# A change to a kernel

A Trainium2 kernel in raw Bass. Each change is traced through the code before it is run; then its result is given, and at the end why.

## The inputs

From the reference program:

~~~python
kernel_name = 'mk_adaln_d1_jaxref_r8_e8f9ed'
~~~

The reference program's inputs, by name, type and shape:

~~~text
L0_attn_x: float32 [8, 256, 128]
L0_attn_W_qkv: float32 [384, 128]
L0_attn_W_o: float32 [128, 128]
L0_ffn_W1: float32 [128, 512]
L0_ffn_b1: float32 [512]
L0_ffn_W2: float32 [512, 128]
L0_ffn_b2: float32 [128]
L0_ffn_ln_gamma: float32 [128]
L0_ffn_ln_beta: float32 [128]
L0_ffn_Wr: float32 [128, 8]
L0_ffn_br: float32 [8]
L0_c: float32 [8, 128]
L0_wmod: float32 [128, 768]
~~~

## The kernel

This version passes the check below. Parts that the changes do not touch are left out, as marked.

~~~python
from contextlib import ExitStack
import math
import numpy as np
import concourse.bass as bass
from concourse import mybir
F32 = mybir.dt.float32
BF16 = mybir.dt.bfloat16
U32 = mybir.dt.uint32
ALU = mybir.AluOpType
ACT = mybir.ActivationFunctionType
AX = mybir.AxisListType
P = 128
B, S, D = 8, 256, 128
NH, HD = 16, 8
NBLK = S // P
FF = 512
NC = FF // P
NE = 8
G = 4
HG = NH // G
NPART = 3
R_PROD = NPART * NPART * HD
R_BIAS = 6
R_MAX = 2
R_S = R_PROD + R_BIAS
R_E = R_S + R_MAX
M_LAG, E_LAG = 7, 12
SEL0 = 4
AT_N1, AT_T, AT_QK, AT_SPLIT, AT_LO, AT_V = 0, 1, 2, 3, 4, 4
AT_NMT = M_LAG + G
AT_OT, AT_Y = E_LAG + G + 1, E_LAG + G + 2
NBITS = 31
NEG = -1.0e30
EPS = 1e-5
ROTS = 3
K_STAT = int(P * FF * 0.1 / 2)
K_B1 = int(FF * 0.1 / 2)
K_B2 = int(D * 0.1 / 2)
ROWS_STEP, VEC_STEP, WO_STEP = 2, 3, 8
ROW_DMAS = 4
T_END = AT_Y + G * (B - 1) + 1
LN_STAT_AT = {37: 0, 40: 1, 43: 2}
LN_USE_AT = {39: 0, 41: 1, 44: 2}
LN_NEXT_AT = {40: 0, 42: 1, 45: 2}
W1_STEP, W2_STEP = 35, 42
B1_STEP, B1_USE, B2_STEP, B2_USE = 25, 43, 7, 10
FFN_STEP = E_LAG + B * G
FIRST_STEP = M_LAG + B * G + 1
NF = 4
assert T_END - FFN_STEP - 1 == NC // 2 and SEL0 + NBITS <= W1_STEP and AT_Y + G * 5 < 43
NPAIR = B // 2
POOL_SETS = 12
def adaln_block(nc, x, w_qkv, w_o, w1, b1, w2, b2, gamma, beta, wr, br, c, wmod,
                k_const, q_const, ident_c, mask_c, parts_dram, rows_dram, out):
    with ExitStack() as ctx:
        def sb(name, shape, dt=F32):
            return ctx.enter_context(nc.sbuf_tensor(name, shape, dt))
        def sem(name):
            return ctx.enter_context(nc.semaphore(name))
        x_all = sb("x_all", [P, B, NBLK, D])
        ident = sb("ident", [P, P])
        mask5 = sb("mask5", [P, HG + 1, P], BF16)
        ones_b = sb("ones_b", [P, P], BF16)
        wqkv_in = sb("wqkv_in", [P, 3, D])
        wo_in = sb("wo_in", [P, D])
        wqkT = sb("wqkT", [P, 2, D])
        wvT = sb("wvT", [P, D])
        woT = sb("woT", [P, D])
        woTg = sb("woTg", [P, B, D])
        w1_sb = sb("w1_sb", [P, FF])
        w2_sb = sb("w2_sb", [P, NC, D])
        w1p = sb("w1p", [P, FF])
        w2p = sb("w2p", [P, NC, D])
        w1a = sb("w1a", [P, FF])
        w2a = sb("w2a", [P, FF])
        b1_bc = sb("b1_bc", [P, FF])
        b2_bc = sb("b2_bc", [P, D])
        b2p_bc = sb("b2p_bc", [P, D])
        br_bc = sb("br_bc", [P, NE])
        vecs = sb("vecs", [NC + 3, P])
        cols = sb("cols", [P, NC + 3])
        colsa = sb("colsa", [P, NC + 3])
        b1p = sb("b1p", [P, NC])
        wr_sb = sb("wr_sb", [P, NE])
        wrg = sb("wrg", [P, NE])
        beta_w = sb("beta_w", [P, P])
        gsum = sb("gsum", [P, 2 * NE])
        c_in = sb("c_in", [B, D])
        c_t = sb("c_t", [P, B])
        c_e = sb("c_e", [P, B])
        c_s = sb("c_s", [P, B])
        wmod_sb = sb("wmod_sb", [P, 6 * D])
        modT = sb("modT", [P, 2, B])
        rows = sb("rows", [B, 4, D])
        rowt = sb("rowt", [B, 2, D])
        rows_bc = sb("rows_bc", [P, B, 4, D])
        st1 = sb("st1", [P, B * NBLK, 6])
        mv1 = sb("mv1", [P, B * NBLK, 2])
        ve1 = sb("ve1", [P, B * NBLK])
        rs1 = sb("rs1", [P, B * NBLK])
        mhalf = sb("mhalf", [P, B * NBLK])
        n1 = sb("n1", [P, 2, NBLK, D])
        h1T = sb("h1T", [P, 2, S])
        part8 = sb("part8", [P, 2, 6, S], BF16)
        resid = sb("resid", [P, 2, S])
        Qs = sb("Qs", [R_E, ROTS, NH, S], BF16)
        Ks = sb("Ks", [R_E, ROTS, NH, S], BF16)
        Vx = sb("Vx", [P, 4, NBLK, NH, 32])
        nmax = sb("nmax", [P, 2, NBLK, NH])
        nmT = sb("nmT", [NH, 2, R_MAX, S], BF16)
        PT = sb("PT", [P, 2, 3, HG * P])
        U = sb("U", [P, 2, S])
        rden = sb("rden", [P, NBLK, HG])
        A = sb("A", [P, 2, NBLK, D])
        AT = sb("AT", [P, S])
        msk = sb("msk", [P, 4, FF], BF16)
        cnt = sb("cnt", [P, 4, NC], BF16)
        ktab = sb("ktab", [P, 4])
        cond = sb("cond", [P, 4], U32)
        cur = sb("cur", [P, 4], U32)
        cand = sb("cand", [P, 4], U32)
        nxt = sb("nxt", [P, 4], U32)
        n2 = sb("n2", [P, 4, D])
        h2 = sb("h2", [P, NPAIR, 4, D])
        h2T = sb("h2T", [P, 2, 4 * P])
        mv3 = sb("mv3", [P, B * NBLK, 2])
        ve3 = sb("ve3", [P, B * NBLK])
        rs3 = sb("rs3", [P, B * NBLK])
        lgT = sb("lgT", [NE, 4 * P])
        lg = sb("lg", [P, 4, NE])
        lt = sb("lt", [P, 4, NE])
        ex = sb("ex", [P, 4, NE])
        eul = sb("eul", [P, 4, NE])
        lmax = sb("lmax", [P, 4])
        esum = sb("esum", [P, 4])
        esum1 = sb("esum1", [P, 4])
        pr = sb("pr", [P, 2, 2, 4])
        hid = sb("hid", [P, 2, NC, 4 * P])
        yt = sb("yt", [P, 2, 4, D])
        ob = sb("ob", [P, 2, 4, D])
        b1a = sb("b1a", [P, FF])
        b2a = sb("b2a", [P, D])
        b2t = sb("b2t", [P, D])
        b2m = sb("b2m", [P, 2, P], BF16)
        rmask = hid.rearrange("p a c t -> p (a c t)").bitcast(BF16).rearrange("p (m k c t) -> p m k c t", m=2, k=2, c=NC)[:, 1]
        rtmp = sb("rtmp", [P, NC])
        banks = [ctx.enter_context(nc.psum_tensor(f"bank{i}", [P, 512], F32)) for i in range(8)]
        psS, psE, psO, psU, psQ, psX = banks[0:2], banks[2:4], banks[4], banks[5], banks[6], banks[7]
        x_in = [sem(f"x_in{b}") for b in range(B)]
        names = ["qkvw_in", "c_in", "ident_in", "wmod_in", "vec_in", "w1_in", "w2_in", "const_in", "bc_in",
                 "pool_set", "dve_set", "act_set", "pe_set",
                 "ln_stat", "ln_rstd", "n1_done", "t_done", "h1_done", "qk_done", "v_done", "v_out",
                 "hi_done", "res_done", "mid_done", "split_done", "s_done", "max_done", "nmT_done", "nmhi_done",
# ... lines 154 to 169 left out
        ROT = lambda b: b % ROTS
        def batch_at(t, offset):
            k = t - offset
            return k // G if k >= 0 and k % G == 0 and k // G < B else None
        def lo_at(t):
            return 0 if t == AT_SPLIT else batch_at(t, AT_LO) or None
        def lagged(t, lag):
            k = t - lag
            return (k // G, k % G, k) if 0 <= k < B * G else (None, None, None)
        def sel_bit(t):
            n = t - SEL0
            return n if 0 <= n < NBITS else None
        SETS = {}
        count = 0
        for name, k in (("sil1", 1), ("sil2", 1), ("silu", 1), ("wq", 1), ("wk", 1), ("wv", 1), ("wo", 1), ("sa", 1),
                        ("modT", 1), ("absg", 1), ("maxg", 1), ("sgn", 1), ("sgn2", 1), ("gates", 1), ("cb", 1),
                        ("rows", 1), ("cols", 1), ("wrg", 1), ("beta", 1), ("gs", 1), ("all", 1)):
            count += k
            SETS[name] = count
        @block.sync
        def _(sp):
# ... lines 191 to 193 left out
            for b in range(1, 3):
                sp.dma_start(x_all[:, b], x[b].rearrange("(i p) d -> p i d", p=P)).then_inc(x_in[b], 16)
            sp.dma_start(w1_sb[:, :], w1).then_inc(q["w1_in"], 16)
            sp.dma_start(w2_sb[:, :, :], w2.rearrange("(c p) d -> p c d", p=P)).then_inc(q["w2_in"], 16)
            sp.dma_start(b1_bc[:, :], b1.partition_broadcast(P)).then_inc(q["bc_in"], 16)
            sp.dma_start(b2_bc[:, :], b2.partition_broadcast(P)).then_inc(q["bc_in"], 16)
# ... lines 200 to 204 left out
            def load_rest():
                for b in range(3, B):
                    sp.dma_start(x_all[:, b], x[b].rearrange("(i p) d -> p i d", p=P)).then_inc(x_in[b], 16)
                sp.wait_ge(q["dve_set"], SETS["rows"])
                sp.dma_start(rows_dram, rows[:, :, :]).then_inc(q["rows_out"], 16)
                sp.wait_ge(q["rows_out"], 16)
                for i in range(ROW_DMAS):
                    bs = slice(i * B // ROW_DMAS, (i + 1) * B // ROW_DMAS)
                    sp.dma_start(rows_bc[:, bs].rearrange("p b r d -> p (b r d)"),
                                 rows_dram[bs].rearrange("b r d -> (b r d)").partition_broadcast(P)).then_inc(rows_in[i], 16)
# ... lines 215 to 228 left out
            def mrows(b):
                sp.wait_ge(q["nmlo_done"], b + 1)
                sp.dma_start(Qs[R_S:R_S + 1, ROT(b)], nmT[:, b % 2, 0, :]).then_inc(mrow_in[b % 2], 16)
                sp.dma_start(Qs[R_S + 1:R_E, ROT(b)], nmT[:, b % 2, 1, :]).then_inc(mrow_in[b % 2], 16)
            for t in range(T_END):
                b = batch_at(t, AT_NMT)
                if b is not None:
                    mrows(b)
                b = lo_at(t)
                if b is not None:
                    stack(b)
                    if b == 0:
                        load_rest()
            for p in range(NPAIR - 1):
                sp.wait_ge(q["ob_done"], p + 1)
                sp.dma_start(out[2 * p:2 * p + 2].rearrange("b (i t) d -> t (b i) d", t=P), ob[:, p % 2]).then_inc(stored[p % 2], 16)
            for k in range(2):
                sp.wait_ge(q["ob_done"], NPAIR + k)
                sp.dma_start(out[B - 2 + k].rearrange("(i t) d -> t i d", t=P),
                             ob[:, (NPAIR - 1) % 2, NBLK * k:NBLK * (k + 1)]).then_inc(stored[(NPAIR - 1) % 2], 16)
            sp.wait_ge(stored[0], 16 * 2)
            sp.wait_ge(stored[1], 16 * 3)
        @block.gpsimd
        def _(gp):
            gp.memset(ones_b[:, :], 1.0).then_inc(q["pool_set"], 1)
            gp.memset(mhalf[:, :], -0.5).then_inc(q["pool_set"], 1)
            for i in range(4):
                gp.memset(Vx[:, i], 1.0).then_inc(q["pool_set"], 1)
            gp.memset(beta_w[:, :], 1.0).then_inc(q["pool_set"], 1)
            for col, k in enumerate((K_STAT - 1, P * FF - K_STAT,
                                     2 * (P * FF - K_STAT) - P * FF, 2 * (K_STAT - 1) - P * FF)):
                gp.memset(ktab[:, col:col + 1], float(k)).then_inc(q["pool_set"], 1)
            def rstd(n0, n1_, k):
                gp.wait_ge(q["ln_stat"], k)
                gp.tensor_scalar(ve1[:, n0:n1_], mv1[:, n0:n1_, 1], EPS, None, op0=ALU.add).then_inc(q["pool_self"], 1)
                gp.wait_ge(q["pool_self"], k)
                gp.tensor_tensor(rs1[:, n0:n1_], ve1[:, n0:n1_], mhalf[:, n0:n1_], op=ALU.pow).then_inc(q["ln_rstd"], 1)
            own = [B]
            def deviation(ready, p, ve, mv, rs, done):
                ks = slice(4 * p, 4 * p + 4)
                own[0] += 1
                gp.wait_ge(q[ready], p + 1)
                gp.tensor_scalar(ve[:, ks], mv[:, ks, 1], EPS, None, op0=ALU.add).then_inc(q["pool_self"], 1)
                gp.wait_ge(q["pool_self"], own[0])
                gp.tensor_tensor(rs[:, ks], ve[:, ks], mhalf[:, ks], op=ALU.pow).then_inc(q[done], 1)
            def second_ln(p):
                deviation("ln2_stat", p, ve1, mv1, rs1, "ln2_rstd")
            def router_ln(p):
                deviation("ln3_stat", p, ve3, mv3, rs3, "ln3_rstd")
            def c_exp(p):
                gp.wait_ge(q["logit_done"], p + 1)
                gp.tensor_tensor(ex[:, :, :], eul[:, :, :], lg[:, :, :], op=ALU.pow).then_inc(q["ex_done"], 1)
            gp.memset(eul[:, :, :], math.e).then_inc(q["pool_set"], 1)
            gp.wait_ge(q["pool_set"], POOL_SETS)
            rstd(0, NBLK, 1)
            def rot(a):
                return a.rearrange("r (h t) -> r h t", h=NH).unsqueeze(1).broadcast_to([a.shape[0], ROTS, NH, S])
            gp.dma_start(Qs[R_PROD:R_S], rot(q_const)).then_inc(q["const_in"], 16)
            gp.dma_start(Ks[R_PROD:R_E], rot(k_const)).then_inc(q["const_in"], 16)
            gp.dma_start(mask5[:, :, :], mask_c.rearrange("p (h k) -> p h k", h=HG + 1)).then_inc(q["const_in"], 16)
            for t in range(T_END):
                if sel_bit(t) is not None:
                    n = sel_bit(t)
                    gp.wait_ge(q["cand_done"], n + 1)
                    if n:
                        gp.wait_ge(q["cnt_done"], n)
                    gp.tensor_scalar(msk[:, 1], w2a[:, :], cand[:, 1:2].bitcast(F32), None, op0=ALU.is_lt).then_inc(q["m_pool"], 1)
                k = (t - B1_STEP) // 2
                if (t - B1_STEP) % 2 == 0 and 0 <= k < 2 * NC:
                    gp.wait_ge(q["b1abs_done"], 1)
                    gp.tensor_scalar(rmask[:, k % 2, k // 2], b1a[:, :], colsa[:, k // 2:k // 2 + 1], None,
                                     op0=(ALU.is_gt, ALU.is_lt)[k % 2]).then_inc(q["b1m_done"], 1)
                b = batch_at(t, AT_QK)
                if b is not None and b + 1 < B:
                    rstd(NBLK * (b + 1), NBLK * (b + 2), b + 2)
                b, g, e = lagged(t, E_LAG)
                if b is not None:
                    for j in range(3):
                        gp.wait_ge(q["exp_done"], 3 * e + j + 1)
                        if j == 0:
                            v = PT[:, e % 2, 0].rearrange("p (h q) -> p h q", h=HG)
                        else:
                            v = PT[:, e % 2, j].rearrange("p (h q) -> p h q", h=2)[:, :, 0:P]
                        gp.affine_select(out=v, in_=v, compare_op=ALU.is_ge, fill=0.0, base=0,
                                         pattern=[[0, v.shape[1]], [1, P]], channel_multiplier=-1).then_inc(q["sel_done"], 1)
                if t in LN_STAT_AT:
                    second_ln(LN_STAT_AT[t])
                if t - 1 in LN_NEXT_AT:
                    router_ln(LN_NEXT_AT[t - 1])
                if t == FFN_STEP:
                    c_exp(0)
            second_ln(NPAIR - 1)
            router_ln(NPAIR - 1)
            for p in range(1, NPAIR):
                c_exp(p)
        @block.scalar
        def _(act):
            act.dma_start(ident[:, :], ident_c).then_inc(q["ident_in"], 16)
            act.dma_start(wqkv_in[:, :, :], w_qkv.rearrange("(j p) d -> p j d", p=P)).then_inc(q["qkvw_in"], 16)
            act.dma_start(wo_in[:, :], w_o).then_inc(q["qkvw_in"], 16)
            act.wait_ge(q["pe_set"], 1)
            act.activation(c_e[:, :], psQ[:, 0:B], ACT.Exp, scale=-1.0).then_inc(q["act_set"], 1)
            def exp_unit(t, j):
                b, g, e = lagged(t, E_LAG)
                if b is None:
                    return
                u = 3 * e + j
                act.wait_ge(q["e_done"], u + 1)
                if e >= 2 and j == 0:
                    act.wait_ge(q["pv_done"], e - 1)
                act.activation(PT[:, e % 2, j], psE[u % 2][:, :], ACT.Exp).then_inc(q["exp_done"], 1)
            def sign_mask(n, col, w):
                if n is None:
                    return
                act.wait_ge(q["cand_done"], n + 1)
                if n:
                    act.wait_ge(q["cnt_done"], n)
                act.activation(msk[:, col], w[:, :], ACT.Sign, bias=cand[:, col:col + 1].bitcast(F32),
                               scale=-(1.0 - 2.0 ** -24)).then_inc(q["m_act"], 1)
            def c_act_h(p):
                act.wait_ge(q["h2T_psum"], p + 1)
                if p >= 2:
                    act.wait_ge(q["f1_done"], 4 * 2 * (p - 1))
                    act.wait_ge(q["lgT_done"], p - 1)
                act.activation(h2T[:, p % 2], (psE[1] if p else psX)[:, :], ACT.Copy).then_inc(q["h2T_done"], 1)
            def c_act_l(p):
                act.wait_ge(q["lgT_done"], p + 1)
                if p:
                    act.wait_ge(q["lg_psum"], p)
                act.activation(lgT[:, :], (psE[1] if p else psX)[0:NE, :], ACT.Copy).then_inc(q["lgT_out"], 1)
            def gelus(n):
                p, w = n // 2, n % 2
                for ch in range(NC):
                    act.wait_ge(q["f1_done"], 4 * n + ch + 1)
                    if n >= 2 and ch == 0:
                        act.wait_ge(q["f2_done"], n - 1)
                    if n == 1 and ch == 0:
                        act.wait_ge(q["b1p_done"], 1)
                    bias = b1p[:, ch:ch + 1] if w else cols[:, ch:ch + 1]
                    act.activation(hid[:, n % 2, ch, :], psF[(4 * n + ch) % NF][:, :], ACT.Gelu_apprx_tanh,
                                   bias=bias).then_inc(q["gelu_done"], 1)
            for t in range(T_END):
                n = sel_bit(t)
                if n == 0:
                    act.wait_ge(q["w1_in"], 16)
                    act.activation(w1a[:, :], w1_sb[:, :], ACT.Abs).then_inc(q["act_set"], 1)
                    act.wait_ge(q["w2_in"], 16)
                    act.activation(w2a[:, :], w2_sb.rearrange("p c d -> p (c d)"), ACT.Abs).then_inc(q["act_set"], 1)
                sign_mask(n, 2, w1a)
                b = batch_at(t, AT_NMT)
                if b is not None:
                    act.wait_ge(q["nmT_done"], b + 1)
                    if b >= 2:
                        act.wait_ge(mrow_in[b % 2], 32 * (b // 2))
                    act.activation(nmT[:, b % 2, 0, :], psX[0:NH, 0:S], ACT.Copy).then_inc(q["nmhi_done"], 1)
                b = batch_at(t, AT_OT)
                if b is not None:
                    act.wait_ge(q["at_done"], b + 1)
                    if b:
                        act.wait_ge(q["y_done"], b)
                    act.activation(AT[:, :], psX[:, 0:S], ACT.Copy).then_inc(q["at_out"], 1)
                b = batch_at(t, AT_V)
                if b is not None:
                    act.wait_ge(q["v_done"], b + 1)
                    if b == 0:
                        act.wait_ge(q["pool_set"], POOL_SETS)
                    if b >= 4:
                        act.wait_ge(q["pv_done"], G * (b - 3))
                    act.activation(Vx[:, b % 4, :, :, 0:HD],
                                   psX[:, 0:S].rearrange("p (i h d) -> p i h d", i=NBLK, h=NH),
                                   ACT.Copy).then_inc(q["v_out"], 1)
                sign_mask(n, 3, w2a)
                exp_unit(t, 0)
                exp_unit(t, 1)
                b, g, e = lagged(t, E_LAG + 1)
                if b is not None:
                    act.wait_ge(q["pv_done"], e + 1)
                    if e >= 2:
                        act.wait_ge(q["ut_done"], e - 1)
                    act.activation(U[:, e % 2], psO[:, 0:S], ACT.Copy).then_inc(q["u_done"], 1)
                exp_unit(t, 2)
                b = batch_at(t, AT_T)
                if b is not None:
                    act.wait_ge(q["t_done"], b + 1)
                    if b >= 2:
                        act.wait_ge(q["v_done"], b - 1)
                    if b == 0:
                        act.wait_ge(q["dve_set"], SETS["modT"])
                    act.activation(h1T[:, b % 2], psQ[:, 0:S], ACT.Identity, scale=modT[:, 1, b:b + 1],
                                   bias=modT[:, 0, b:b + 1]).then_inc(q["h1_done"], 1)
                b = batch_at(t, AT_QK)
                if b is not None:
                    act.wait_ge(q["qk_done"], b + 1)
                    if b >= 2:
                        act.wait_ge(part_w[b % 2], 32 * (b // 2))
                    act.activation(part8[:, b % 2, 0:4:3, :], psQ.rearrange("p (a t) -> p a t", a=2),
                                   ACT.Copy).then_inc(q["hi_done"], 1)
                if t == FIRST_STEP:
                    c_act_h(0)
                if t == FIRST_STEP + 1:
                    c_act_l(0)
                if t == FFN_STEP:
                    gelus(0)
            for n in range(1, 2 * NPAIR):
                gelus(n)
                if n % 2 and n // 2 + 1 < NPAIR:
                    c_act_h(n // 2 + 1)
                    c_act_l(n // 2 + 1)
        @block.tensor
        def _(pe):
            mm = nc.tensor.matmul
            tr = nc.tensor.transpose
            pe.wait_ge(q["c_in"], 16)
            pe.wait_ge(q["ident_in"], 16)
            tr(psQ[:, 0:B], c_in[:, :], ident[0:B, 0:B]).then_inc(q["pe_set"], 1)
            pe.wait_ge(q["qkvw_in"], 32)
            for j in range(3):
                tr(psS[0][:, j * P:(j + 1) * P], wqkv_in[:, j, :], ident[:, :])
            tr(psS[0][:, 3 * P:4 * P], wo_in[:, :], ident[:, :]).then_inc(q["pe_set"], 1)
            pe.wait_ge(q["dve_set"], SETS["silu"])
            pe.wait_ge(q["wmod_in"], 16)
            for j in range(2):
                last = mm(psE[0][:, j * B:(j + 1) * B], wmod_sb[:, j * D:(j + 1) * D], c_s[:, :], start=True, stop=True)
            last.then_inc(q["pe_set"], 1)
            mm(psE[1][0:B, 0:512], c_s[:, :], wmod_sb[:, 2 * D:6 * D], start=True, stop=True).then_inc(q["pe_set"], 1)
            def vectors():
                pe.wait_ge(q["vec_in"], 16 * 6)
                tr(psS[1][:, 0:NC + 3], vecs[:, :], ident[0:NC + 3, 0:NC + 3]).then_inc(q["pe_set"], 1)
            def router_sums():
                pe.wait_ge(q["pool_set"], POOL_SETS)
                pe.wait_ge(q["dve_set"], SETS["beta"])
                mm(psO[:, 0:NE], beta_w[:, :], wrg[:, :], start=True, stop=True)
                mm(psO[:, NE:2 * NE], woTg[:, 0, :], wr_sb[:, :], start=True, stop=True).then_inc(q["pe_set"], 1)
            def s_unit(t, j):
                b, g, m = lagged(t, M_LAG)
                if b is None:
                    return
                u, r, bank = 3 * m + j, ROT(b), psS[(3 * m + j) % 2]
                if m == 0 and j == 0:
                    pe.wait_ge(q["const_in"], 16 * 3)
                    pe.wait_ge(q["dve_set"], SETS["all"])
                if g == 0 and j == 0:
                    pe.wait_ge(stack_in[r], 96 * (b // ROTS + 1))
                if u >= 2:
                    pe.wait_ge(q["max_done"], u - 1)
                if j == 0:
                    mm(bank[:, :], mask5[:, HG, :], mask5[:, 0:HG, :].rearrange("p h k -> p (h k)"), start=True, stop=False, skip_group_check=True)
                    for i in range(HG):
                        h = HG * g + i
                        last = mm(bank[:, i * P:(i + 1) * P], Qs[0:R_S, r, h, 0:P], Ks[0:R_S, r, h, 0:P],
                                  start=False, stop=True, skip_group_check=True)
                else:
                    mm(bank.rearrange("p (h k) -> p h k", h=2)[:, :, P:S], mask5[:, HG, :], mask5[:, 0:2, :],
                       start=True, stop=False, skip_group_check=True)
                    for i in range(2):
                        h = HG * g + 2 * (j - 1) + i
                        last = mm(bank[:, i * S:(i + 1) * S], Qs[0:R_S, r, h, P:S], Ks[0:R_S, r, h, :],
                                  start=False, stop=True, skip_group_check=True)
                last.then_inc(q["s_done"], 1)
            def e_unit(t, j):
                b, g, e = lagged(t, E_LAG)
                if b is None:
                    return
                u, r, bank = 3 * e + j, ROT(b), psE[(3 * e + j) % 2]
                if g == 0 and j == 0:
                    pe.wait_ge(mrow_in[b % 2], 32 * (b // 2 + 1))
                if u >= 2:
                    pe.wait_ge(q["exp_done"], u - 1)
                if j == 0:
                    for i in range(HG):
                        h = HG * g + i
                        last = mm(bank[:, i * P:(i + 1) * P], Ks[0:R_E, r, h, P:S], Qs[0:R_E, r, h, P:S],
                                  start=True, stop=True, skip_group_check=True)
                else:
                    for i in range(2):
                        h = HG * g + 2 * (j - 1) + i
                        last = mm(bank[:, i * S:(i + 1) * S], Ks[0:R_E, r, h, 0:P], Qs[0:R_E, r, h, :],
                                  start=True, stop=True, skip_group_check=True)
                last.then_inc(q["e_done"], 1)
            def pv(t):
                b, g, e = lagged(t, E_LAG + 1)
                if b is None:
                    return
                pe.wait_ge(q["sel_done"], 3 * e + 3)
                if g == 0:
                    pe.wait_ge(q["v_out"], b + 1)
                if e:
                    pe.wait_ge(q["u_done"], e)
                pt0 = PT[:, e % 2, 0].rearrange("p (h q) -> p h q", h=HG)
                for i in range(HG):
                    h = HG * g + i
                    mm(psO[32 * i:32 * i + 32, 0:S], Vx[:, b % 4, 0, h, :],
                       PT[:, e % 2, 1 + i // 2, (i % 2) * S:(i % 2 + 1) * S], start=True, stop=False,
                       skip_group_check=True)
                for i in range(HG):
                    h = HG * g + i
                    last = mm(psO[32 * i:32 * i + 32, P:S], Vx[:, b % 4, 1, h, :], pt0[:, i, :],
                              start=False, stop=True, skip_group_check=True)
                last.then_inc(q["pv_done"], 1)
            def ut(t):
                b, g, e = lagged(t, E_LAG + 1)
                if b is None:
                    return
                pe.wait_ge(q["u_done"], e + 1)
                if e:
                    pe.wait_ge(q["a_done"], e)
                for i in range(NBLK):
                    last = tr(psU[:, i * P:(i + 1) * P], U[:, e % 2, i * P:(i + 1) * P], ident[:, :])
                last.then_inc(q["ut_done"], 1)
            free_x = [None]
            def claim_x(reader):
                if free_x[0]:
                    pe.wait_ge(*free_x[0])
                free_x[0] = reader
            def c_pe_h(p):
                pe.wait_ge(q["h2_done"], p + 1)
                if p == 0:
                    claim_x((q["h2T_done"], 1))
                elif p > 1:
                    pe.wait_ge(q["lgT_out"], p)
                for i in range(4):
                    last = tr((psE[1] if p else psX)[:, i * P:(i + 1) * P], h2[:, p, i, :], ident[:, :])
                last.then_inc(q["h2T_psum"], 1)
            def c_pe_l(p):
                pe.wait_ge(q["h2T_done"], p + 1)
                if p == 0:
                    claim_x((q["lgT_out"], 1))
                mm((psE[1] if p else psX)[0:NE, :], wrg[:, :], h2T[:, p % 2], start=True, stop=True).then_inc(q["lgT_done"], 1)
            def c_pe_t(p):
                pe.wait_ge(q["lgT_out"], p + 1)
                claim_x((q["lg_read"], p + 1))
                for i in range(4):
                    last = tr(psX[:, i * NE:(i + 1) * NE], lgT[:, i * P:(i + 1) * P], ident[0:NE, 0:NE])
                last.then_inc(q["lg_psum"], 1)
            def f1(n, chunks=range(NC)):
                p, w = n // 2, n % 2
                wt = w1p if w else w1_sb
                if w == 0:
                    pe.wait_ge(q["h2T_done"], p + 1)
                if n == 1:
                    pe.wait_ge(q["pert_done"], 1)
                for ch in chunks:
                    k = NC * n + ch
                    if k < 2:
                        pe.wait_ge(q["max_done"], 3 * G * B)
                    elif k == 2:
                        pe.wait_ge(q["res_done"], B)
                    elif k == 3:
                        pe.wait_ge(q["exp_done"], 3 * G * B)
                    else:
                        pe.wait_ge(q["gelu_done"], k - NF + 1)
                    mm(psF[k % NF][:, :], wt[:, ch * P:(ch + 1) * P], h2T[:, p % 2], start=True, stop=True).then_inc(q["f1_done"], 1)
            def f2(n):
                p, w = n // 2, n % 2
                wt, bank = (w2p, psU) if w else (w2_sb, psO)
                if p:
                    pe.wait_ge(q["y_read"], n - 1)
                if n == 1:
                    pe.wait_ge(q["pert_done"], 2)
                pe.wait_ge(q["gelu_done"], 4 * (n + 1))
                for i in range(4):
                    if n == 2 * NPAIR - 1 and i == 2:
                        last.then_inc(q["f2_done"], 1)
                        claim_x(None)
                        bank = psX
                    for ch in range(NC):
                        last = mm(bank[:, i * P:(i + 1) * P], hid[:, n % 2, ch, i * P:(i + 1) * P], wt[:, ch, :],
                                  start=(ch == 0), stop=(ch == NC - 1), skip_group_check=True)
                last.then_inc(q["f2_done"], 1)
            def count(n):
                if n is None:
                    return
                claim_x((q["cnt_out"], n + 1))
                pe.wait_ge(q["m_dve"], n + 1)
                pe.wait_ge(q["m_act"], 2 * n + 2)
                pe.wait_ge(q["m_pool"], n + 1)
                for col in range(4):
                    for ch in range(NC):
                        last = mm(psX[:, col * NC + ch:col * NC + ch + 1], msk[:, col, ch * P:(ch + 1) * P],
                                  ones_b[:, 0:1], start=True, stop=True, skip_group_check=True)
                last.then_inc(q["cnt_done"], 1)
            def total(n):
                if n is None:
                    return
                claim_x((q["cond_done"], n + 1))
                for ch in range(NC):
                    last = mm(psX[:, 0:4], ones_b[:, :], cnt[:, :, ch], start=(ch == 0), stop=(ch == NC - 1))
                last.then_inc(q["tot_done"], 1)
            for t in range(T_END):
                n = sel_bit(t)
                if t == B1_USE:
                    pe.wait_ge(q["b1m_done"], 2 * NC)
                    claim_x((q["b1p_done"], 1))
# ... lines 622 to 626 left out
                    last.then_inc(q["b1rank"], 1)
                if t == B2_USE:
                    pe.wait_ge(q["b2m_done"], 1)
                    claim_x((q["b2p_done"], 1))
# ... lines 631 to 669 left out
                if b is not None:
                    pe.wait_ge(q["n1_done"], b + 1)
                    if b == 0:
                        pe.wait_ge(q["dve_set"], SETS["silu"])
                    else:
                        pe.wait_ge(q["res_done"], b)
                    for i in range(NBLK):
# ... lines 677 to 679 left out
                if b is not None:
# ... lines 681 to 683 left out
                    last.then_inc(q["qk_done"], 1)
                if t == VEC_STEP - 1:
                    vectors()
                if t == VEC_STEP:
                    router_sums()
                if t == FIRST_STEP:
# ... lines 690 to 712 left out
        def _(v):
            ve = nc.vector
            own = [0]
            def then_self(inst):
                own[0] += 1
                inst.then_inc(q["dve_self"], 1)
                v.wait_ge(q["dve_self"], own[0])
            def absolute(dst, src):
                return ve.tensor_scalar(dst.bitcast(U32), src.bitcast(U32), 0x7FFFFFFF, None, op0=ALU.bitwise_and)
            def ln1(b):
                v.wait_ge(x_in[b], 16)
                for i in range(NBLK):
                    last = ve.bn_stats(st1[:, 2 * b + i, :], x_all[:, b, i, :])
                then_self(last)
                for i in range(NBLK):
                    last = ve.bn_aggr(mv1[:, 2 * b + i, :], st1[:, 2 * b + i, :])
                last.then_inc(q["ln_stat"], 1)
            ln1(0)
            ds = lambda inst: inst.then_inc(q["dve_set"], 1)
            v.wait_ge(q["act_set"], 1)
            ds(ve.tensor_scalar(c_e[:, :], c_e[:, :], 1.0, None, op0=ALU.add))
            v.wait_ge(q["dve_set"], SETS["sil1"])
            ds(ve.reciprocal(c_e[:, :], c_e[:, :]))
            v.wait_ge(q["dve_set"], SETS["sil2"])
            ds(ve.tensor_tensor(c_s[:, :], psQ[:, 0:B], c_e[:, :], op=ALU.mult))
            v.wait_ge(q["pe_set"], 2)
# ... lines 739 to 747 left out
            def make_rows():
                v.wait_ge(q["pe_set"], 4)
                pg = psE[1][0:B, :].rearrange("b (r d) -> b r d", r=4)
                ds(absolute(rows[:, 0:2, :], pg[:, 0:4:3, :]))
                v.wait_ge(q["dve_set"], SETS["absg"])
                ds(ve.tensor_scalar(rows[:, 0:2, :], rows[:, 0:2, :], 0.25, None, op0=ALU.max))
                ds(ve.tensor_scalar(rowt[:, :, :], pg[:, 0:4:3, :], 0.0, 2.0, op0=ALU.is_ge, op1=ALU.mult))
                v.wait_ge(q["dve_set"], SETS["sgn"])
                ds(ve.tensor_scalar(rowt[:, :, :], rowt[:, :, :], -1.0, None, op0=ALU.add))
                v.wait_ge(q["dve_set"], SETS["sgn2"])
                ds(ve.tensor_tensor(rows[:, 0:2, :], rows[:, 0:2, :], rowt[:, :, :], op=ALU.mult))
                ds(ve.tensor_scalar(rows[:, 2, :], pg[:, 2, :], 1.0, None, op0=ALU.add))
                ds(ve.tensor_copy(rows[:, 3, :], pg[:, 1, :]))
            def vector_columns():
                v.wait_ge(q["pe_set"], 5)
                ds(ve.tensor_copy(cols[:, :], psS[1][:, 0:NC + 3]))
                v.wait_ge(q["dve_set"], SETS["cols"])
                ds(ve.tensor_scalar(wrg[:, :], wr_sb[:, :], cols[:, NC + 1:NC + 2], None, op0=ALU.mult))
                ds(ve.tensor_copy(woTg[:, 0, :], cols[:, NC + 2:NC + 3].broadcast_to([P, P])))
            def router_constants():
                v.wait_ge(q["pe_set"], 6)
                ds(ve.tensor_copy(gsum[:, 0:NE], psO[:, 0:NE]))
                ds(ve.tensor_tensor(gsum[:, NE:2 * NE], psO[:, NE:2 * NE], br_bc[:, :], op=ALU.add))
                v.wait_ge(q["pool_set"], POOL_SETS)
            def or_next(dst, n):
                bit = 1 << (NBITS - 1 - n)
                ve.tensor_scalar(dst[:, 0:2], cur[:, 0:2], bit, None, op0=ALU.bitwise_or)
                return ve.tensor_scalar(dst[:, 2:4], cur[:, 2:4], bit - 1, None, op0=ALU.bitwise_or)
            def first_cand():
                then_self(ve.memset(cur[:, :], 0))
                v.wait_ge(q["act_set"], 3)
                then_self(or_next(cand, 0))
                or_next(nxt, 1).then_inc(q["cand_done"], 1)
            def dve_mask(n):
                v.wait_ge(q["cand_done"], n + 1)
                ve.tensor_scalar(msk[:, 0], w1a[:, :], cand[:, 0:1].bitcast(F32), None, op0=ALU.is_lt).then_inc(q["m_dve"], 1)
            def settle(n, between):
                bit = NBITS - 1 - n
# ... lines 786 to 801 left out
            def maxima(t, j):
# ... lines 803 to 809 left out
                if j == 0:
                    ve.tensor_reduce(nmax[:, b % 2, 0, HG * g:HG * (g + 1)], bank.rearrange("p (h k) -> p h k", h=HG),
                                     axis=AX.X, op=ALU.max, negate=True).then_inc(q["max_done"], 1)
                else:
                    h = HG * g + 2 * (j - 1)
                    ve.tensor_reduce(nmax[:, b % 2, 1, h:h + 2], bank.rearrange("p (h k) -> p h k", h=2),
                                     axis=AX.X, op=ALU.max, negate=True).then_inc(q["max_done"], 1)
            def second_stats(p):
                xp = x_all[:, 2 * p:2 * p + 2].rearrange("p b i d -> p (b i) d")
                v.wait_ge(q["x2_done"], 2 * p + 2)
                for i in range(4):
                    last = ve.bn_stats(st1[:, 4 * p + i, :], xp[:, i, :])
                then_self(last)
                for i in range(4):
                    last = ve.bn_aggr(mv1[:, 4 * p + i, :], st1[:, 4 * p + i, :])
                last.then_inc(q["ln2_stat"], 1)
            def second_use(p):
# ... lines 827 to 835 left out
                for r, src in ((2, n2), (3, h2[:, p])):
                    for k in range(2):
                        ks = slice(2 * k, 2 * k + 2)
                        last = ve.tensor_tensor(h2[:, p, ks, :], src[:, ks, :],
                                                rows_bc[:, 2 * p + k, r, :].unsqueeze(1).broadcast_to([P, NBLK, D]),
                                                op=ALU.mult if r == 2 else ALU.add)
                    if r == 2:
                        then_self(last)
                last.then_inc(q["h2_done"], 1)
            def router_stats(p):
                v.wait_ge(q["h2_done"], p + 1)
                for i in range(4):
                    last = ve.bn_stats(st1[:, 4 * p + i, :], h2[:, p, i, :])
                then_self(last)
                for i in range(4):
                    last = ve.bn_aggr(mv3[:, 4 * p + i, :], st1[:, 4 * p + i, :])
                last.then_inc(q["ln3_stat"], 1)
# ... lines 853 to 867 left out
            def router_weights(p):
# ... lines 869 to 876 left out
                for w in range(2):
                    last = ve.tensor_tensor(yt[:, w], (b2p_bc if w else b2_bc)[:, :].unsqueeze(1).broadcast_to([P, 4, D]),
                                            pr[:, p % 2, w, :].unsqueeze(2).broadcast_to([P, 4, D]), op=ALU.mult)
                then_self(last)
                then_self(ve.tensor_tensor(yt[:, 1], yt[:, 1], yt[:, 0], op=ALU.add))
            def combine(n):
# ... lines 883 to 885 left out
                elif p < NPAIR - 1:
                    pieces = ((psU, range(4)),)
                else:
                    pieces = ((psU, range(2)), (psX, range(2, 4)))
                for k, (bank, blocks) in enumerate(pieces):
# ... lines 891 to 907 left out
            def find_tiers(a, top, bot):
                t0, t1 = msk[:, 0], msk[:, 1]
                then_self(ve.tensor_scalar(t0, a, top.bitcast(F32), None, op0=ALU.is_ge))
                then_self(ve.scalar_tensor_tensor(t1, a, bot.bitcast(F32), t0, op0=ALU.is_le, op1=ALU.is_gt))
                then_self(ve.tensor_tensor(t1, t1, t0, op=ALU.subtract))
            def perturb(w, dst):
                then_self(ve.scalar_tensor_tensor(dst, w, 0.8, msk[:, 1], op0=ALU.mult, op1=ALU.mult))
                ve.tensor_tensor(dst, dst, w, op=ALU.add).then_inc(q["pert_done"], 1)
            def tiers(low, high, w, dst, tmp, k, done):
                then_self(ve.tensor_scalar(tmp, high, float(k - 1), None, op0=ALU.is_le))
                then_self(ve.scalar_tensor_tensor(dst, low, float(k - 1), tmp, op0=ALU.is_le, op1=ALU.is_gt))
                then_self(ve.tensor_tensor(dst, dst, tmp, op=ALU.subtract))
                then_self(ve.scalar_tensor_tensor(dst, w, 0.8, dst, op0=ALU.mult, op1=ALU.mult))
                ve.tensor_tensor(dst, dst, w, op=ALU.add).then_inc(q[done], 1)
            def bias_sizes():
                v.wait_ge(q["bc_in"], 32)
                absolute(colsa[:, :], cols[:, :])
                absolute(b1a[:, :], b1_bc[:, :]).then_inc(q["b1abs_done"], 1)
            def perturb_b1():
                v.wait_ge(q["b1rank"], 1)
                tiers(psX[:, 0:NC], psX[:, NC:2 * NC], cols[:, 0:NC], b1p[:, :], rtmp[:, :], K_B1, "b1p_done")
            def b2_masks():
                then_self(absolute(b2a[:, :], b2_bc[:, :]))
                for k, op in enumerate((ALU.is_gt, ALU.is_lt)):
                    last = ve.tensor_scalar(b2m[:, k], b2a[:, :], colsa[:, NC:NC + 1], None, op0=op)
                last.then_inc(q["b2m_done"], 1)
            def perturb_b2():
                v.wait_ge(q["b2rank"], 1)
                tiers(psX[:, 0:P], psX[:, P:2 * P], b2_bc[:, :], b2p_bc[:, :], b2t[:, :], K_B2, "b2p_done")
            def last_parts(b):
                i = b % 2
                v.wait_ge(q["mid_done"], b + 1)
                ve.tensor_tensor(part8[:, i, 2:6:3, :], resid[:, :, :], part8[:, i, 1:5:3, :], op=ALU.subtract).then_inc(q["split_done"], 1)
            for t in range(T_END):
                n = sel_bit(t)
                if t == B1_USE:
                    perturb_b1()
                if t == SEL0:
                    first_cand()
                    dve_mask(0)
# ... lines 948 to 953 left out
                if b is not None:
                    v.wait_ge(q["y_done"], b + 1)
                    ve.tensor_tensor(x_all[:, b], x_all[:, b], psX[:, 0:S].rearrange("p (i d) -> p i d", i=NBLK),
                                     op=ALU.add).then_inc(q["x2_done"], 1)
                if t == B2_USE:
                    perturb_b2()
                maxima(t, 1)
# ... lines 961 to 968 left out
                def reciprocals():
                    if b is not None:
                        v.wait_ge(q["ut_done"], e + 1)
                        ve.reciprocal(rden[:, :, :], psU[:, 0:S].rearrange("p (i h r) -> p i h r", i=NBLK, h=HG)[:, :, :, HD]
                                      ).then_inc(q["rd_done"], 1)
                if n is not None:
                    settle(n, reciprocals)
                else:
                    reciprocals()
                if b is not None:
# ... lines 979 to 1008 left out
                if b is not None and b + 1 < B:
                    ln1(b + 1)
                if t == ROWS_STEP:
                    make_rows()
                if t == VEC_STEP:
                    vector_columns()
                if t == VEC_STEP + 1:
                    router_constants()
                b = t - WO_STEP
                if 0 <= b < B:
                    v.wait_ge(rows_in[b * ROW_DMAS // B], 16)
                    ve.tensor_tensor(woTg[:, b, :], woT[:, :], rows_bc[:, b, 0, :], op=ALU.mult).then_inc(q["wog_done"], 1)
                flat = lambda a: a.rearrange("p c d -> p (c d)")
                if t == W1_STEP:
                    find_tiers(w1a[:, :], cur[:, 2:3], cur[:, 0:1])
                if t == W1_STEP + 1:
                    perturb(w1_sb[:, :], w1p[:, :])
                if t == W2_STEP:
                    find_tiers(w2a[:, :], cur[:, 1:2], cur[:, 3:4])
                if t == W2_STEP + 1:
                    perturb(flat(w2_sb), flat(w2p))
                if t == VEC_STEP:
                    bias_sizes()
                if t == B2_STEP:
                    b2_masks()
                if t == FFN_STEP:
# ... lines 1035 to 1042 left out
            for n in range(2 * NPAIR):
                combine(n)
                p = n // 2 + 1
                if p < NPAIR:
                    (router_weights if n % 2 else router_logits)(p)
def slopes():
    start = 2 ** (-2 ** (-(math.log2(NH) - 3)))
    return np.asarray([start * start ** i for i in range(NH)], np.float32)
def bf16_bits(a):
    return (np.ascontiguousarray(a, np.float32).view(np.uint32) >> 16).astype(np.uint16)
# ... lines 1053 to 1071 left out
_INS = [("L0_attn_x", "x"), ("L0_attn_W_qkv", "w_qkv"), ("L0_attn_W_o", "w_o"), ("L0_ffn_W1", "w1"), ("L0_ffn_b1", "b1"),
        ("L0_ffn_W2", "w2"), ("L0_ffn_b2", "b2"), ("L0_ffn_ln_gamma", "gamma"), ("L0_ffn_ln_beta", "beta"),
        ("L0_ffn_Wr", "wr"), ("L0_ffn_br", "br"), ("L0_c", "c"), ("L0_wmod", "wmod")]
def kernel(**inputs):
# ... lines 1076 to 1080 left out
    args = [nc.dram_tensor(n, a.shape, mybir.dt.from_np(a.dtype), kind="ExternalInput").ap() for n, a in arrays.items()]
    parts = nc.dram_tensor("parts", [B, 8, P, S], BF16, kind="Internal").ap()
    rows = nc.dram_tensor("rows_out", [B, 4, D], F32, kind="Internal").ap()
    out = nc.dram_tensor("out_0", [B, S, D], F32, kind="ExternalOutput").ap()
    args = [a.bitcast(BF16) if a.dtype == mybir.dt.uint16 else a for a in args]
    adaln_block(nc, *args, parts, rows, out)
    r = run_bass_kernel_spmd(nc, [arrays], core_ids=[0])
    return r.results[0]["out_0"]
~~~

## The check

Each version is built for the chip and then run in the instruction-level simulator with its race detector on. The run must end, and the outputs must be finite and agree with the reference within bounds. A version can fail by a data race, a semaphore race, a deadlock, NaN or inf, wrong values, a read of memory that it has not written, or a refusal by the build. The simulator fills memory that was never written with NaN and refuses most reads of bytes that still belong to an earlier tile.

## Change 1, to the kernel above

~~~diff
--- before.py
+++ after.py
@@ -25,7 +25,7 @@
 R_S = R_PROD + R_BIAS
 R_E = R_S + R_MAX
 M_LAG, E_LAG = 7, 12
-SEL0 = 4
+SEL0 = 5
 AT_N1, AT_T, AT_QK, AT_SPLIT, AT_LO, AT_V = 0, 1, 2, 3, 4, 4
 AT_NMT = M_LAG + G
 AT_OT, AT_Y = E_LAG + G + 1, E_LAG + G + 2
@@ -36,14 +36,14 @@
 K_STAT = int(P * FF * 0.1 / 2)
 K_B1 = int(FF * 0.1 / 2)
 K_B2 = int(D * 0.1 / 2)
-ROWS_STEP, VEC_STEP, WO_STEP = 2, 3, 8
+ROWS_STEP, VEC_STEP, WO_STEP = 2, 6, 11
 ROW_DMAS = 4
 T_END = AT_Y + G * (B - 1) + 1
 LN_STAT_AT = {37: 0, 40: 1, 43: 2}
 LN_USE_AT = {39: 0, 41: 1, 44: 2}
 LN_NEXT_AT = {40: 0, 42: 1, 45: 2}
-W1_STEP, W2_STEP = 35, 42
-B1_STEP, B1_USE, B2_STEP, B2_USE = 25, 43, 7, 10
+W1_STEP, W2_STEP = 36, 42
+B1_STEP, B1_USE, B2_STEP, B2_USE = 25, 43, 10, 13
 FFN_STEP = E_LAG + B * G
 FIRST_STEP = M_LAG + B * G + 1
 NF = 4
@@ -328,6 +328,10 @@
             act.dma_start(wo_in[:, :], w_o).then_inc(q["qkvw_in"], 16)
             act.wait_ge(q["pe_set"], 1)
             act.activation(c_e[:, :], psQ[:, 0:B], ACT.Exp, scale=-1.0).then_inc(q["act_set"], 1)
+            act.wait_ge(q["w1_in"], 16)
+            act.activation(w1a[:, :], w1_sb[:, :], ACT.Abs).then_inc(q["act_set"], 1)
+            act.wait_ge(q["w2_in"], 16)
+            act.activation(w2a[:, :], w2_sb.rearrange("p c d -> p (c d)"), ACT.Abs).then_inc(q["act_set"], 1)
             def exp_unit(t, j):
                 b, g, e = lagged(t, E_LAG)
                 if b is None:
@@ -369,11 +373,6 @@
                                    bias=bias).then_inc(q["gelu_done"], 1)
             for t in range(T_END):
                 n = sel_bit(t)
-                if n == 0:
-                    act.wait_ge(q["w1_in"], 16)
-                    act.activation(w1a[:, :], w1_sb[:, :], ACT.Abs).then_inc(q["act_set"], 1)
-                    act.wait_ge(q["w2_in"], 16)
-                    act.activation(w2a[:, :], w2_sb.rearrange("p c d -> p (c d)"), ACT.Abs).then_inc(q["act_set"], 1)
                 sign_mask(n, 2, w1a)
                 b = batch_at(t, AT_NMT)
                 if b is not None:
@@ -466,7 +465,7 @@
                 u, r, bank = 3 * m + j, ROT(b), psS[(3 * m + j) % 2]
                 if m == 0 and j == 0:
                     pe.wait_ge(q["const_in"], 16 * 3)
-                    pe.wait_ge(q["dve_set"], SETS["all"])
+                    pe.wait_ge(q["dve_set"], SETS["cols"])
                 if g == 0 and j == 0:
                     pe.wait_ge(stack_in[r], 96 * (b // ROTS + 1))
                 if u >= 2:
@@ -514,6 +513,8 @@
                     pe.wait_ge(q["v_out"], b + 1)
                 if e:
                     pe.wait_ge(q["u_done"], e)
+                else:
+                    pe.wait_ge(q["dve_set"], SETS["all"])
                 pt0 = PT[:, e % 2, 0].rearrange("p (h q) -> p h q", h=HG)
                 for i in range(HG):
                     h = HG * g + i
~~~

### Trace

**Step 1. Inventory.**
- Constants: SEL0 4→5, VEC_STEP 3→6, WO_STEP 8→11, W1_STEP 35→36, B2_STEP/B2_USE 7/10→10/13. These move `vectors` (psS[1]), `router_sums` (psO), `woTg`, the bit search (psX, msk, cand) and the b2 ranks (psX, b2m).
- ACT preamble: two Abs activations, writing w1a and w2a, `act_set` 2 and 3, with waits on w1_in and w2_in.
- ACT loop: the same two Abs and their waits removed.
- `s_unit`: first wait on dve_set lowered from "all" to "cols".
- `pv`: at e == 0, a new wait on dve_set "all".

**Step 2. Constants and asserts.** T_END = 18+28+1 = 47 and FFN_STEP = 44; 47-44-1 = 2 = NC//2. SEL0+NBITS = 36 <= 36 holds. AT_Y+20 = 38 < 43 holds. The bits run at t = 5..35. `find_tiers` for W1 runs at t=36, after the last settle at t=35, and `perturb` at t=37. `find_tiers` overwrites msk 0 and 1. The last count reading them is the one for n=30, whose result settle must consume; settle's body is left out, but W1_STEP keeps the same one-step distance from the last bit. The W2 use of msk stays at 42, and B1's comparisons use rmask, not msk.

**Step 3. dve_set numbering.** sil1=1, sil2=2, silu=3, wq..wo=4..7, sa=8, modT=9, absg=10, maxg=11, sgn=12, sgn2=13, gates=14, cb=15, rows=16, cols=17, wrg=18, beta=19, gs=20, all=21. `make_rows` has seven `ds`, giving 10..16. `vector_columns` gives 17 (cols), 18 (wrg), 19 (beta copy into woTg[:,0]). `router_constants` gives 20 and 21. All come from DVE, which the Trainium skill's PSUM page lists among the strict FIFO queues, so 17 means the cols copy has finished.

**Step 4. psS[1].** `vectors()` writes psS[1] on PE at t=5; `vector_columns` reads it on DVE at t=6. The first `s_unit` is t=7: u=0 in psS[0], u=1 in psS[1]. Could u=1 overwrite before the cols copy reads? The m==0, j==0 wait for dve_set 17 stands ahead of u=0, so u=1 is behind that copy. psS[0]'s weight copies and psE's readers in `make_rows` all lie at or below 16.

**Step 5. Is the lower wait a cycle?** PE at t=7 needs DVE's t=6 tail. DVE at t=6 needs pe_set 5 (PE t=5) and the search's count/total of t=6, both earlier on PE than t=7. `router_sums` on PE at t=6 waits for 19, the end of that same DVE `vector_columns`, which itself asks only for pe_set 5. DVE at t=7 meets maxima first and `router_constants` afterwards, with pe_set 6 already issued by PE at t=6. So PE's t=7 no longer needs anything DVE does after its maxima of t=7. No cycle appears.

**Step 6. psO.** `router_sums` writes psO columns 0:16 at t=6, and DVE reads them at t=7. The next psO writer is `pv` at t=13, e=0. `if e: ... else: pe.wait_ge(q["dve_set"], SETS["all"])` stands before the first matmul, and 21 is the second gsum read, after the first in FIFO order. For e=1 PE order carries it. That protection was moved rather than lost.

**Step 7. What else leaned on the early `router_sums`?** It formerly sat at t=3 with waits on pool_set and beta; now it sits at t=6. Three dependents come earlier on PE.
- `count(0)` at t=5 reads ones_b, a Pool memset. It waits m_pool >= 1; the Pool mask follows `gp.wait_ge(q["pool_set"], POOL_SETS)`, and the memsets are 1+1+4+1+4+1 = 12. Ordered.
- settle's ktab reads: left out in detail, but the total they depend on comes after that same count.
- The V product at t=4 needs wvT (6). ACT's h1T waited for modT (9) at t=1, and a product of h1T comes after h1_done, so 6 is covered.

**Step 8. Abs move.** Waits: w1_in and w2_in come from SP DMAs issued before its `load_rest`; the printed ones carry no wait, and lines 191-193 are left out. ACT's own ident and weight DMAs are issued earlier. Increments remain Exp=1, w1a=2, w2a=3, in order on one FIFO engine, so DVE's wait for 1 still means Exp. Readers of w1a and w2a: DVE after `v.wait_ge(q["act_set"], 3)` in `first_cand`; Pool and ACT's own Sign after cand_done, which follows that wait. Operands are SBUF fp32, legal for ACT.

**Step 9. woTg.** router_sums reads woTg[:,0] as beta data; DVE overwrites it at t=11. `router_constants` at t=7 waited pe_set 6, so that matmul is done. Writes run t=11..18 for b=0..7. y(0) is at t=18 and needs only b=0, already written at t=11; y(7) is at 46.

**Step 10. b2 move.** bias_sizes at t=6 writes colsa after cols was waited for and waits bc_in 32; b2_masks at t=10 reads colsa, with many completed self-waits between, and then signals b2m_done. PE at t=13 waits that and claims psX; the next claimer waits b2p_done. DVE's perturb_b2 at t=13 precedes maxima(13,1). Does t=13 add a blocker? New there are pv(0) and ut(0): they wait sel_done 3 from Pool's t=12 and u_done from ACT, neither of which needs psX. No y is read before t=18, so DVE has no earlier psX claim in the way. Lines 631-669 and 948-953 are left out; the printed positions show no crossing.

**Step 11. Search phase shift.** t=5 starts with no scores running; t=35 ends beside NMT of b=6, a combination already met at t=31 with b=5. Each claim carries its own n+1 target, so the shift alters no count. B1's rmask comparisons at 25..39 and claim at 43 are unaffected.

**Step 12. Weighing.** No fault was found. The riskiest new access is the first score matmul into psS[1] at t=7, closed by the wait for SETS["cols"]; psO is closed by the new wait in `pv`. The remaining doubt lies in left-out lines. The forecast is that the check passes.

Verdict before the run: it passes the check (chance of passing: 88 in 100).

### Result

The version passed the check. It also gave the right result on a Trainium2 chip.

## Why change 1 passed

A near version deadlocked:

~~~text
DeadlockException: Deadlock detected!
simulate(): machine quiescent with 10 timeline(s) still parked — deadlock:
  Core 0: DVE waits for PE, PE waits for DVE.
  Core 0: DVE is stuck at I-3949 (TensorReduce, kernel.py:813): s_done (Sem133) is 0 and must be >= 1. PE I-1394 (Matmult, kernel.py:480) would add 1, but comes 5 instructions after I-1389, where PE is stuck; 95 more instructions would add to it.
  Core 0: PE is stuck at I-1389 (EventSemaphore, just before kernel.py:477): dve_set (Sem118) is 16 and must be >= 21. DVE I-3997 (TensorCopy, kernel.py:765) would add 1, but comes 28 instructions after I-3949, where DVE is stuck; 4 more instructions would add to it.
[cut]
~~~

From that version to this one:

~~~diff
--- before.py
+++ after.py
@@ -37,5 +37,5 @@
 K_B1 = int(FF * 0.1 / 2)
 K_B2 = int(D * 0.1 / 2)
-ROWS_STEP, VEC_STEP, WO_STEP = 2, 8, 11
+ROWS_STEP, VEC_STEP, WO_STEP = 2, 6, 11
 ROW_DMAS = 4
 T_END = AT_Y + G * (B - 1) + 1
@@ -329,4 +329,8 @@
             act.wait_ge(q["pe_set"], 1)
             act.activation(c_e[:, :], psQ[:, 0:B], ACT.Exp, scale=-1.0).then_inc(q["act_set"], 1)
+            act.wait_ge(q["w1_in"], 16)
+            act.activation(w1a[:, :], w1_sb[:, :], ACT.Abs).then_inc(q["act_set"], 1)
+            act.wait_ge(q["w2_in"], 16)
+            act.activation(w2a[:, :], w2_sb.rearrange("p c d -> p (c d)"), ACT.Abs).then_inc(q["act_set"], 1)
             def exp_unit(t, j):
                 b, g, e = lagged(t, E_LAG)
@@ -368,13 +372,6 @@
                     act.activation(hid[:, n % 2, ch, :], psF[(4 * n + ch) % NF][:, :], ACT.Gelu_apprx_tanh,
                                    bias=bias).then_inc(q["gelu_done"], 1)
-            def weight_sizes():
-                act.wait_ge(q["w1_in"], 16)
-                act.activation(w1a[:, :], w1_sb[:, :], ACT.Abs).then_inc(q["act_set"], 1)
-                act.wait_ge(q["w2_in"], 16)
-                act.activation(w2a[:, :], w2_sb.rearrange("p c d -> p (c d)"), ACT.Abs).then_inc(q["act_set"], 1)
             for t in range(T_END):
                 n = sel_bit(t)
-                if t == SEL0 - 1:
-                    weight_sizes()
                 sign_mask(n, 2, w1a)
                 b = batch_at(t, AT_NMT)
@@ -469,5 +466,5 @@
                 if m == 0 and j == 0:
                     pe.wait_ge(q["const_in"], 16 * 3)
-                    pe.wait_ge(q["dve_set"], SETS["all"])
+                    pe.wait_ge(q["dve_set"], SETS["cols"])
                 if g == 0 and j == 0:
                     pe.wait_ge(stack_in[r], 96 * (b // ROTS + 1))
@@ -517,4 +514,6 @@
                 if e:
                     pe.wait_ge(q["u_done"], e)
+                else:
+                    pe.wait_ge(q["dve_set"], SETS["all"])
                 pt0 = PT[:, e % 2, 0].rearrange("p (h q) -> p h q", h=HG)
                 for i in range(HG):
~~~

The weak place is the first score matmul. In `s_unit`, PE waits on `dve_set` before writing psS, and DVE's `maxima` then waits for `s_done`. Both engines run their streams in order, so a set that DVE makes after that `maxima` can never release PE.

The near version had VEC_STEP 8 and waited for `SETS["all"]`. Its message shows DVE at the TensorReduce with s_done 0, and PE wanting dve_set 21 while it stands at 16. Sixteen is where `make_rows` ends. `vector_columns` and `router_constants` lay behind the blocked reduce.

Here VEC_STEP 6 puts `vector_columns` in t=6, before the t=7 maxima, and `pe.wait_ge(q["dve_set"], SETS["cols"])` asks only 17. Both edits matter: at step 6 with "all", PE would need 21 while `router_constants` runs at t=7 after `maxima(t, 1)`, with 19 reached (not run). The wait for 17 still covers DVE's read of psS[1]. The psO reads that "all" protected are now guarded by the `else` wait in `pv` at e=0, t=13.

In the original, VEC_STEP 3 placed `router_constants` at t=4, before any score. The rule comes from the code's order and the message. The chip run also gave the right result.

The trace in hindsight. The forecast was right. Step 5 decided it, with step 3's count (cols 17, all 21) and step 6's psO guard. Step 10 gives a false reason for "DVE has no earlier psX claim in the way": y is not the sole user, since the search's `count` and `total` also claim psX from t=5 on, with `cnt_out` and `cond_done` as readers. The last of these before `perturb_b2` belong to n=7 at t=12, whose `settle` call stands earlier on DVE; `settle` for n=8 stands after `perturb_b2`. Step 5 also assumed that the t=6 count and total stand before `router_sums` on PE; those calls are left out, and `router_sums` waits for 19 from DVE's `vector_columns`, so the opposite order could have closed a cycle. The run settles both for deadlock. Steps 2, 7, 8 and 10 name left-out lines or lean on them.

To carry over. When a setup block moves later in a step-ordered kernel, list every wait on its count and check that the signalling engine reaches that count before it blocks on the waiter; when a wait is lowered, find where each buffer it protected is now guarded.
